# A change to a kernel

A Trainium2 kernel in raw Bass. Each change is traced through the code before it is run; then its result is given, and at the end why.

## The inputs

From the reference program:

~~~python
kernel_name = 'mk_cond_seq_d4_seqx_r8_6e42ae'
~~~

The reference program's inputs, by name, type and shape:

~~~text
x: float32 [32, 32, 256]
itok_B_1_2: int32 [32]
itok_B_17_1546: int32 [32]
_lenS: int32 [32]
L0_cond_W_down: float32 [3, 256, 128]
L0_cond_b_down: float32 [3, 128]
L0_cond_W_up: float32 [3, 128, 256]
L0_cond_b_up: float32 [3, 256]
L0_cond_gamma: float32 [3, 256]
L0_cond_beta: float32 [3, 256]
L1_cond_Wq: float32 [256, 256]
L1_cond_Wk: float32 [256, 256]
L1_cond_Wv: float32 [256, 256]
L1_cond_Wp: float32 [256, 256]
L1_cond_bp: float32 [256]
L1_cond_cW1: float32 [256, 1024]
L1_cond_cb1: float32 [1024]
L1_cond_cW2: float32 [1024, 256]
L1_cond_cb2: float32 [256]
L1_cond_mW1: float32 [512, 1024]
L1_cond_mb1: float32 [1024]
L1_cond_mW2: float32 [1024, 256]
L1_cond_mb2: float32 [256]
L2_cond_W_down: float32 [3, 256, 128]
L2_cond_b_down: float32 [3, 128]
L2_cond_W_up: float32 [3, 128, 256]
L2_cond_b_up: float32 [3, 256]
L2_cond_gamma: float32 [3, 256]
L2_cond_beta: float32 [3, 256]
L3_cond_W_down: float32 [3, 256, 128]
L3_cond_b_down: float32 [3, 128]
L3_cond_W_up: float32 [3, 128, 256]
L3_cond_b_up: float32 [3, 256]
L3_cond_ln_w: float32 [3, 256]
L3_cond_ln_b: float32 [3, 256]
~~~

## The kernel

This version passes the check below. Parts that the changes do not touch are left out, as marked.

~~~python
from contextlib import ExitStack
import concourse.bass as bass
from concourse import mybir
F32 = mybir.dt.float32
F32R = mybir.dt.float32r
I32 = mybir.dt.int32
U32 = mybir.dt.uint32
ALU = mybir.AluOpType
ACT = mybir.ActivationFunctionType
X_AXIS = mybir.AxisListType.X
P = 128
B, S, D = 32, 32, 256
N = B * S
R = 3
KD = D // P
HID = 4 * D
JT = HID // P
HALF = N // 2
G = HALF // P
WB = P // S
CHUNKS = (B + R * (WB - 1)) // WB
POS = B + WB
LN_EPS = 1e-5
SCALE = float(D) ** -0.5
BD, GAMMA0, BETA0, GAMMA2, BETA2 = (0, 1, 2), 3, 5, 7, 9
PER_ROLE = 11
BP = PER_ROLE * R
# ... lines 28 to 97 stand in the diff
    with ExitStack() as ctx:
        at = [(nc.sbuf_base + 31) // 32 * 32]
        def place(name, shape, dt, offset=None):
            size = 4
            for n in shape[1:]:
                size *= n
            size = (size + 31) // 32 * 32
            if offset is None:
                offset = at[0]
                at[0] += size
            return nc.alloc_sbuf_tensor_at(name, shape, dt, offset=offset)
        def sem(name):
            return ctx.enter_context(nc.semaphore(name))
        bank = [ctx.enter_context(nc.psum_tensor(f"bank{b}", [P, 512], F32)) for b in range(8)]
        ident = place("ident", [P, P], F32)
        pos_row = place("pos_row", [P, POS], F32)
# ... lines 114 to 119 stand in the diff
        seq_col = place("seq_col", [P, 1], F32)
# ... lines 121 to 124 left out
        power = place("power", [P, 1], F32)
# ... lines 126 to 141 left out
        chunk_role = place("chunk_role", [P, CHUNKS], F32)
# ... lines 143 to 145 left out
        chunk_role_i = place("chunk_role_i", [P, CHUNKS], I32)
# ... lines 147 to 153 stand in the diff
        role_hot = place("role_hot", [P, CHUNKS, R], F32)
        vec_rows = place("vec_rows", [ROWS, P], F32)
        vecs = place("vecs", [P, ROWS], F32)
        picked = place("picked", [P, PER_ROLE, CHUNKS, R], F32)
        chunk_vecs = place("chunk_vecs", [P, PER_ROLE, CHUNKS], F32)
        target = place("target", [P, KD, POS], F32)
# ... lines 160 to 167 stand in the diff
        zB = [place(f"zB{i}", [P, KD, P], F32) for i in range(XSLOTS)]
        hB = [place(f"hB{i}", [P, P], F32) for i in range(XSLOTS)]
        yB = [place(f"yB{i}", [P, D], F32) for i in range(YSLOTS)]
        statsA = place("statsA", [P, YSLOTS, 6], F32)
        mvA = place("mvA", [P, YSLOTS, 2], F32)
        rstdA = place("rstdA", [P, YSLOTS, 2], F32)
        statsB = place("statsB", [P, YSLOTS, 6], F32)
# ... lines 175 to 199 stand in the diff
        weighed = place("weighed", [P, G, S], F32)
# ... lines 201 to 204 left out
        z = [place(f"z_{x}", [P, KD, HALF], F32R) for x in "hl"]
# ... lines 206 to 222 stand in the diff
        pool_own = sem("pool_own")
# ... lines 224 to 236 stand in the diff
        fold_high = sem("fold_high")
        fold_ready = sem("fold_ready")
        w_high = sem("w_high")
        w_ready = sem("w_ready")
        order_ready = sem("order_ready")
        sumA_ready = sem("sumA_ready")
        sumB_ready = sem("sumB_ready")
# ... lines 244 to 251 stand in the diff
        varA_ready = sem("varA_ready")
        rstdA_ready = sem("rstdA_ready")
        normA_ready = sem("normA_ready")
# ... lines 255 to 262 stand in the diff
        varB_ready = sem("varB_ready")
        rstdB_ready = sem("rstdB_ready")
# ... lines 265 to 283 left out
        outer_ps = sem("outer_ps")
# ... lines 285 to 288 left out
        x2_ready = sem("x2_ready")
# ... lines 290 to 296 stand in the diff
            return a[w][t * 4 * P:(t + 1) * 4 * P, :].rearrange("(k p) n -> p k n", p=P)
# ... lines 298 to 312 left out
        down_w = {0: "L0_cond_W_down", 2: "L2_cond_W_down", 3: "L3_cond_W_down"}
# ... lines 314 to 316 left out
        def _(sp):
# ... lines 318 to 324 left out
            def piece(p):
                slot, _ = filling(p)
                src, view, _ = pieces[p]
                if p == 1:
                    sp.wait_ge(wT_ps, 2)
                elif p == 2:
                    sp.wait_ge(fold_ps, KD)
# ... lines 332 to 391 stand in the diff
            def take(b, done, value):
                if read[b]:
                    pe.wait_ge(*read[b])
                read[b] = (done, value)
            def split_matmul(dst, w, x, first, last):
                pe.matmul(dst, w[0], x[0], start=first, stop=False)
                pe.matmul(dst, w[0], x[1], start=False, stop=False)
# ... lines 399 to 405 stand in the diff
                pe.wait_ge(sorts_ready, 1)
                take(1, order_ready, 1)
                for n in range(2):
                    mm = pe.matmul(bank[1][:, n * POS:(n + 1) * POS], spread[:, n, :], sorts[:, :],
# ... lines 410 to 415 stand in the diff
                    for i in range(KD):
# ... lines 417 to 420 left out
            def fold():
                for n, (left, right) in enumerate((("q", "k"), ("v", None))):
# ... lines 423 to 429 left out
                    mm.then_inc(fold_ps, 1)
# ... lines 431 to 473 stand in the diff
                for m in range(KD):
                    tr = pe.transpose(bank[b][:, m * P:(m + 1) * P], yA[i % YSLOTS][:, m * P:(m + 1) * P], ident[:, :])
                tr.then_inc(normA_T_ps, 1)
# ... lines 477 to 508 left out
            def mix(h):
                pe.wait_ge(tokens_ready, 2 * (h + 1))
                pe.wait_ge(probs_ready, h + 1)
                for m in range(KD):
# ... lines 513 to 516 left out
                    mm.then_inc(mix_ps, 1)
            def attend(h):
                pe.wait_ge(fold_ready, 2)
                pe.wait_ge(z_ready, KD * (h + 1))
# ... lines 521 to 527 stand in the diff
                    pe.wait_ge(ao_ready, KD * (h + 1))
                    w, x = cw1, [(ao[h], k) for k in range(KD)]
                else:
                    pe.wait_ge(w_ready, 8)
# ... lines 532 to 537 left out
            def outer(phase, part=None):
# ... lines 539 to 547 left out
                for k in tiles:
                    pe.wait_ge(g_ready, phase * JT + k + 1)
                    for m in range(KD):
                        mm = split_matmul(bank[m][:, :], [v[:, k, m * P:(m + 1) * P] for v in w],
                                          [v[:, k, :] for v in g], k == 0, k == JT - 1)
# ... lines 553 to 559 stand in the diff
            for name, *args in steps:
                if name in do:
# ... lines 562 to 578 stand in the diff
                act.wait_ge(order_ps, 1)
                act.copy(order[:, :, :].rearrange("p a b -> p (a b)"), bank[1][:, 0:2 * POS]).then_inc(order_ready, 1)
# ... lines 581 to 588 left out
            def load0(c):
                act.wait_ge(xT_ps, c + 1)
                if c >= XSLOTS:
                    act.wait_ge(downA_ps, c - XSLOTS + 1)
                act.copy(xA[c % XSLOTS][:, :, :].rearrange("p k n -> p (k n)"),
                         bank[chain_bank(0, c)][:, 0:D]).then_inc(xA_ready, 1)
            def down(layer, c):
                src = bank[chain_bank(layer, c)][:, D:D + P]
                if layer == 3:
# ... lines 598 to 624 stand in the diff
            def norm2(c):
                act.wait_ge(normA_T_ps, lane_a(2, c) + 1)
                if c >= XSLOTS:
                    act.wait_ge(downB_ps, c - XSLOTS + 1)
                for m in range(KD):
                    ins = act.activation(zB[c % XSLOTS][:, m, :], bank[chain_bank(2, c)][:, m * P:(m + 1) * P],
                                         ACT.Identity, bias=chunk_vecs[:, BETA2 + m, c:c + 1],
                                         scale=chunk_vecs[:, GAMMA2 + m, c:c + 1])
                ins.then_inc(zB_ready, 1)
# ... lines 634 to 656 left out
            def attend(h):
                for m in range(KD):
                    act.wait_ge(attend_ps, KD * h + m + 1)
                    act.activation(ao[h][0][:, m, :], bank[m][:, :], ACT.Identity,
# ... lines 661 to 667 stand in the diff
                    act.wait_ge(g_ready, n - 1)
                act.activation(g_full[n % 2][:, :], bank[b][:, :], ACT.Gelu, bias=bias)
                if phase and j == 0:
                    act.wait_ge(outer_ps, KD * phase)
                act.activation(g[0][:, j, :], bank[b][:, :], ACT.Gelu,
# ... lines 673 to 678 stand in the diff
            do = {"vectors": vectors, "order": find_order, "fold_transpose": fold_transpose, "fold": fold,
# ... lines 680 to 686 left out
        def _(dve):
            own = [0]
            def link(ins):
                own[0] += 1
                ins.then_inc(dve_own, 1)
                dve.wait_ge(dve_own, own[0])
            def find_windows():
                dve.wait_ge(constants, 2)
# ... lines 695 to 700 stand in the diff
                link(dve.tensor_scalar(key_col[:, 0:1], role_col_i[:, 0:1], 0.0, float(R - 1), ALU.max, ALU.min))
# ... lines 702 to 719 left out
                link(dve.tensor_tensor(later[:, :, :], chunk4_row[:, :].unsqueeze(1).to_broadcast([P, 2, CHUNKS]),
# ... lines 721 to 726 stand in the diff
                link(dve.scalar_tensor_tensor(out=start[:, :], in0=later[:, 1, :], scalar=short[:, 1:2],
# ... lines 728 to 734 left out
            def find_order():
                dve.wait_ge(order_ready, 1)
                link(dve.scalar_tensor_tensor(out=reach[:, :, :], in0=reach[:, :, :], scalar=seq_col[:, 0:1],
# ... lines 738 to 744 stand in the diff
                link(dve.tensor_tensor(row_at[:, :], row_at[:, :], valid[:, :], ALU.mult))
                dve.tensor_scalar(row_at_i[:, :], row_at[:, :], spare_col[:, 0:1], None, ALU.add).then_inc(rows_ready, 1)
            def vectors():
                dve.wait_ge(vectors_ready, 1)
# ... lines 749 to 757 stand in the diff
                    ins = dve.tensor_scalar(target[:, m, :], order[:, 1, :], (part_col, part_col2)[m][:, 0:1],
# ... lines 759 to 764 stand in the diff
                                      w[0][:, :, :].rearrange("p k n -> p (k n)").bitcast(F32),
                                      ALU.subtract).then_inc(fold_ready, 1)
            def weights(p):
                slot, fill = filling(p)
# ... lines 769 to 815 stand in the diff
                dve.wait_ge(rstdA_ready, i + 1)
                dve.tensor_scalar(yA[k][:, :], yA[k][:, :], mvA[:, k, 0:1], rstdA[:, k, 1:2],
# ... lines 818 to 824 stand in the diff
                                              op0=ALU.subtract, op1=ALU.mult))
# ... lines 826 to 862 left out
            def attend(h):
                for m in range(KD):
                    dve.wait_ge(ao_high, KD * h + m + 1)
                    dve.scalar_tensor_tensor(out=ao[h][1][:, m, :], in0=bank[m][:, :],
                                             scalar=vecs[:, BP + m:BP + m + 1], in1=ao[h][0][:, m, :].bitcast(F32),
                                             op0=ALU.add, op1=ALU.subtract).then_inc(ao_ready, 1)
            def hidden(phase, j):
                n = phase * JT + j
# ... lines 871 to 876 stand in the diff
# ... lines 877 to 912 left out
        def _(pool):
            own = [0]
            def link(ins):
                own[0] += 1
# ... lines 917 to 922 stand in the diff
# ... lines 923 to 934 left out
# ... lines 935 to 978 stand in the diff
# ... lines 979 to 984 left out
            def outer(phase, part=None):
                if phase < 2:
                    for m in range(KD):
# ... lines 988 to 998 stand in the diff
            for k in range(YSLOTS):
                pool.wait_ge(out_done[k], 16 * len(range(k, CHUNKS, YSLOTS)))
# ... lines 1001 to 1015 left out
~~~

## The check

Each version is built for the chip and then run in the instruction-level simulator with its race detector on. The run must end, and the outputs must be finite and agree with the reference within bounds. A version can fail by a data race, a semaphore race, a deadlock, NaN or inf, wrong values, a read of memory that it has not written, or a refusal by the build. The simulator fills memory that was never written with NaN and refuses most reads of bytes that still belong to an earlier tile. The race detector takes semaphore waits and drains, with what follows from them, as order. Queue order serves between TensorE's matmuls and transposes, except in the row-tile case below; on another engine it does not order a compute instruction's write after an earlier compute instruction's read, whatever the distance. It also counts as data races, when nothing orders them, two engines on one PSUM bank and 32-partition quadrant, reads included; two matmuls from different row tiles of one tiling mode into one bank and quadrant; and two Pool instructions in which different Q7 cores both read or both write the same 16 partitions, the cores being counted from each operand's start partition. A wait on an engine's compute instruction covers its earlier compute instructions. Most reads of SBUF or PSUM bytes last written under another tensor's name are refused, padding included.

## Change 1, to the kernel above

~~~diff
--- before.py
+++ after.py
@@ -28,70 +28,56 @@
 CB1, CB2 = BP + KD, BP + KD + JT
 MB1, MB2 = CB2 + KD, CB2 + KD + JT
 ROWS = MB2 + KD
-XSLOTS, YSLOTS, WSLOTS = 2, 3, 4
+XSLOTS, YSLOTS, WSLOTS, TSLOTS = 3, 4, 4, 6
+DVE_PIECES = 2
 STAGE = 3
 ADAPTER_BANKS = 4
-CHAIN_BANKS = (5, 6, 7, 5, 6, 7, 4, 3, 2, 5)
-RING = (2, 3, 4)
 def plan():
-    steps = [("vectors",), ("order",), ("fold_transpose",), ("fold",)]
+    steps = [("fold_transpose",), ("fold",), ("order",), ("vectors",), ("weights", 0), ("weights", 1),
+             ("weights", 2), ("weights", 3)]
     def tick0(t):
         for name, c in (("norm0", t - 3), ("up", t - 2), ("down", t - 1), ("load0", t)):
             if 0 <= c < CHUNKS:
                 steps.append((name, c) if name in ("norm0", "load0") else (name, 0, c))
-    def chain_tick(t, chunks, every):
-        stages = ("load2", "down2", "up2", "norm2", "down3", "up3", "norm3")
-        for c in chunks:
-            k = t - every * (c - chunks[0])
-            if 0 <= k < len(stages):
-                name = stages[k]
-                if name in ("down2", "up2"):
-                    steps.append((name[:-1], 2, c))
-                elif name in ("down3", "up3"):
-                    steps.append((name[:-1], 3, c))
-                else:
-                    steps.append((name, c))
-    weights = [("weights", p) for p in range(4)]
+    def chain_tick(t, lo, hi):
+        for name, late in (("up2", 1), ("norm3", 3), ("norm2", 1), ("load2", -1), ("down2", 0), ("up3", 2),
+                           ("down3", 1)):
+            c = lo + t - late
+            if lo <= c < hi:
+                steps.append((name[:-1], int(name[-1]), c) if name[:-1] in ("up", "down") else (name, c))
     for t in range(9):
         tick0(t)
-        if t >= 4 and t < 8:
-            steps.append(weights[t - 4])
-    steps += [("tokens", 0), ("project", 0)]
+    steps.extend([("tokens", 0), ("project", 0)])
     tick0(9)
-    steps += [("scores", 0)]
+    steps.extend([("scores", 0)])
     tick0(10)
     tick0(11)
-    steps += [("mix", 0)]
+    steps.extend([("mix", 0)])
     tick0(12)
-    steps += [("tokens", 1), ("project", 1), ("attend", 0), ("scores", 1)]
-    steps += [("hidden", 0, j) for j in range(4)]
-    steps += [("mix", 1), ("tables",)]
-    steps += [("hidden", 0, j) for j in range(4, 6)]
-    steps += [("attend", 1)]
-    steps += [("hidden", 0, j) for j in range(6, 8)]
-    steps += [("weights", 4), ("outer", 0), ("weights", 5)]
+    steps.extend([("tokens", 1), ("project", 1), ("attend", 0), ("scores", 1)])
+    steps.extend([("hidden", 0, j) for j in range(4)])
+    steps.extend([("mix", 1)])
+    steps.extend([("hidden", 0, j) for j in range(4, 6)])
+    steps.extend([("attend", 1)])
+    steps.extend([("hidden", 0, j) for j in range(6, 8)])
+    steps.extend([("weights", 4), ("outer", 0), ("weights", 5)])
     for j in range(JT):
         steps.append(("hidden", 1, j))
         if j in (1, 4):
             steps.append(("weights", 6 + (j == 4)))
-    steps += [("outer", 1), ("weights", 8)]
+    steps.extend([("outer", 1), ("weights", 8)])
     for j in range(JT):
         steps.append(("hidden", 2, j))
         if j == 3:
             steps.append(("weights", 9))
-    steps += [("outer", 2)]
-    first = list(range(4))
+    steps.extend([("outer", 2)])
     for j in range(JT):
+        chain_tick(j - 1, 0, 4)
         steps.append(("hidden", 3, j))
-        chain_tick(j, first, 2)
-    steps += [("outer", 3, 0)]
-    for t in range(JT, 6 + 2 * 3 + 1):
-        chain_tick(t, first, 2)
-        if t - JT + 1 < 4:
-            steps.append(("outer", 3, t - JT + 1))
-    rest = list(range(4, CHUNKS))
-    for t in range(6 + 2 * (len(rest) - 1) + 1):
-        chain_tick(t, rest, 2)
+    for q in range(4):
+        steps.append(("outer", 3, q))
+    for t in range(-1, CHUNKS - 4 + 3):
+        chain_tick(t, 4, CHUNKS)
     return steps
 def build(nc, a, out):
     steps = plan()
@@ -114,6 +100,7 @@
         chunk4_row = place("chunk4_row", [P, CHUNKS], F32)
         role_row = place("role_row", [P, R, B], F32)
         four_row = place("four_row", [P, R, 8], F32)
+        tok_col = place("tok_col", [P, 1], F32)
         role_in = place("role_in", [P, CHUNKS, R], F32)
         part_col = place("part_col", [P, 1], F32)
         part_col2 = place("part_col2", [P, 1], F32)
@@ -147,7 +134,7 @@
         order = place("order", [P, 2, POS], F32)
         reach = place("reach", [P, CHUNKS, POS], F32)
         seq_at = place("seq_at", [P, CHUNKS], F32)
-        seq_at_i = place("seq_at_i", [P, CHUNKS], I32)
+        from_row_i = place("from_row_i", [P, CHUNKS], U32)
         valid = place("valid", [P, CHUNKS], F32)
         row_at = place("row_at", [P, CHUNKS], F32)
         row_at_i = place("row_at_i", [P, CHUNKS], U32)
@@ -160,8 +147,8 @@
         stage = [place(f"stage{i}", [P, HID], F32) for i in range(STAGE)]
         wdA = [place(f"wdA{i}", [P, KD, P], F32) for i in range(WSLOTS)]
         wuA = [place(f"wuA{i}", [P, D], F32) for i in range(WSLOTS)]
-        wdB = [place(f"wdB{i}", [P, KD, P], F32) for i in range(YSLOTS)]
-        wuB = [place(f"wuB{i}", [P, D], F32) for i in range(YSLOTS)]
+        wdB = [place(f"wdB{i}", [P, KD, P], F32) for i in range(WSLOTS)]
+        wuB = [place(f"wuB{i}", [P, D], F32) for i in range(WSLOTS)]
         xA = [place(f"xA{i}", [P, KD, P], F32) for i in range(XSLOTS)]
         hA = [place(f"hA{i}", [P, P], F32) for i in range(XSLOTS)]
         yA = [place(f"yA{i}", [P, D], F32) for i in range(YSLOTS)]
@@ -175,25 +162,28 @@
         mvB = place("mvB", [P, YSLOTS, 2], F32)
         rstdB = place("rstdB", [P, YSLOTS, 2], F32)
         table = {}
-        for name in ("bu2", "gamma2", "beta2", "gamma3", "beta3"):
+        for name in ("gamma3", "beta3"):
             table[name] = place(f"table_{name}", [P, R, D], F32)
+        bu_rows = place("bu_rows", [P, D], F32)
+        bu = [place(f"bu_{x}", [P, D], F32R) for x in "hl"]
+        hot_col = place("hot_col", [P, CHUNKS], F32)
+        hot = place("hot", [P, CHUNKS, P], F32R)
         x1T = place("x1T", [P, KD, POS * S], F32)
         cw1_at = at[0]
         cw1 = [place(f"cw1_{x}", [P, KD, HID], F32R) for x in "hl"]
+        cw2_at = at[0]
         cw2 = [place(f"cw2_{x}", [P, JT, D], F32R) for x in "hl"]
         mw2 = [place(f"mw2_{x}", [P, JT, D], F32R, cw1_at + n * 4 * JT * D) for n, x in enumerate("hl")]
         ao = [[place(f"ao{h}_{x}", [P, KD, HALF], F32R) for x in "hl"] for h in range(2)]
         g = [place(f"g_{x}", [P, JT, HALF], F32R) for x in "hl"]
         g_full = [place(f"g_full{i}", [P, HALF], F32) for i in range(2)]
         early = at[0]
-        for name in ("bu0", "bu3"):
-            table[name] = place(f"table_{name}", [P, R, D], F32)
-        x_tok = [place(f"x_tok{i}", [P, D], F32) for i in range(4)]
+        x_tok = [place(f"x_tok{i}", [P, D], F32) for i in range(TSLOTS)]
+        y_T = place("y_T", [P, KD, HALF], F32, at[0])
         wT = {w: place(f"wT_{w}", [P, KD, D], F32) for w in "qkv"}
         wqk = [place(f"wqk_{x}", [P, KD, D], F32R) for x in "hl"]
         wvp = [place(f"wvp_{x}", [P, KD, D], F32R) for x in "hl"]
         x1 = [place(f"x1_{x}", [P, KD, HALF], F32R) for x in "hl"]
-        y_T = place("y_T", [P, KD, HALF], F32)
         x1_tok = place("x1_tok", [P, G, D], F32)
         probs_T = place("probs_T", [P, G, P], F32)
         dots = place("dots", [P, G, S], F32)
@@ -206,17 +196,22 @@
         early_end = at[0]
         at[0] = early
         mw1 = [place(f"mw1_{x}", [P, 2 * KD, HID], F32R) for x in "hl"]
-        cms = [[place(f"cms{h}_{x}", [P, KD, HALF], F32R) for x in "hl"] for h in range(2)]
+        cms = [[place(f"cms0_{x}", [P, KD, HALF], F32R) for x in "hl"],
+               [place(f"cms1_{x}", [P, KD, HALF], F32R, cw2_at + n * 4 * KD * HALF) for n, x in enumerate("hl")]]
         cms_full = place("cms_full", [P, KD, HALF], F32)
         at[0] = max(at[0], early_end)
         ids_in = sem("ids_in")
         vectors_in = sem("vectors_in")
-        table0_in = sem("table0_in")
         tables_in = sem("tables_in")
         stage_in = [sem(f"stage_in{i}") for i in range(STAGE)]
         wA_in = [sem(f"wA_in{i}") for i in range(WSLOTS)]
-        wB_in = [sem(f"wB_in{i}") for i in range(YSLOTS)]
-        x_in = [sem(f"x_in{i}") for i in range(4)]
+        wB_in = [sem(f"wB_in{i}") for i in range(WSLOTS)]
+        x_in = [sem(f"x_in{i}") for i in range(TSLOTS)]
+        bu_in = sem("bu_in")
+        bu_high = sem("bu_high")
+        bu_ready = sem("bu_ready")
+        hot_col_ready = sem("hot_col_ready")
+        hot_ready = sem("hot_ready")
         out_done = [sem(f"out_done{i}") for i in range(YSLOTS)]
         constants = sem("constants")
         dve_own = sem("dve_own")
@@ -224,13 +219,12 @@
         sorts_ready = sem("sorts_ready")
         order_ps = sem("order_ps")
         chunks_ready = sem("chunks_ready")
-        seqs_ready = sem("seqs_ready")
+        rows_in_ready = sem("rows_in_ready")
         rows_ready = sem("rows_ready")
         vectors_ps = sem("vectors_ps")
         vectors_ready = sem("vectors_ready")
         chunk_vecs_ready = sem("chunk_vecs_ready")
         target_ready = sem("target_ready")
-        beta_ready = sem("beta_ready")
         wT_ps = sem("wT_ps")
         wT_ready = sem("wT_ready")
         fold_ps = sem("fold_ps")
@@ -244,8 +238,9 @@
         dots_copied = sem("dots_copied")
         x2_sum = sem("x2_sum")
         xT_ps = sem("xT_ps")
+        resA_ready = sem("resA_ready")
+        resB_ready = sem("resB_ready")
         xA_ready = sem("xA_ready")
-        resA_ready = sem("resA_ready")
         downA_ps = sem("downA_ps")
         hA_ready = sem("hA_ready")
         upA_ps = sem("upA_ps")
@@ -255,8 +250,6 @@
         normA_T_ps = sem("normA_T_ps")
         x1_window = sem("x1_window")
         zB_ready = sem("zB_ready")
-        resB_half = sem("resB_half")
-        resB_ready = sem("resB_ready")
         downB_ps = sem("downB_ps")
         hB_ready = sem("hB_ready")
         upB_ps = sem("upB_ps")
@@ -290,7 +283,9 @@
         def lane_a(layer, c):
             return c if layer == 0 else CHUNKS + c
         def chain_bank(layer, c):
-            return ADAPTER_BANKS + c % 4 if layer == 0 else CHAIN_BANKS[c]
+            return ADAPTER_BANKS + c % 4
+        def ring_bank(phase, j):
+            return 2 + j % (3 if phase < 2 else 2)
         def rows(w, t):
             return a[w][t * P:(t + 1) * P, :]
         def four_tiles(w, t):
@@ -332,60 +327,45 @@
                 elif p > 2:
                     sp.wait_ge(w_ready, p - STAGE + 1)
                 sp.dma_start(view(slot), src).then_inc(stage_in[slot], 16)
+            role = []
             def adapter_weights(layer, c):
                 if layer == 3:
-                    slot, down, up, done = c % YSLOTS, wdB, wuB, wB_in
-                    if c >= YSLOTS:
-                        sp.wait_ge(upB_ps, c - YSLOTS + 1)
+                    slot, down, up, done = c % WSLOTS, wdB, wuB, wB_in
+                    if c >= WSLOTS:
+                        sp.wait_ge(upB_ps, c - WSLOTS + 1)
                 else:
                     i = lane_a(layer, c)
                     slot, down, up, done = i % WSLOTS, wdA, wuA, wA_in
                     if i >= WSLOTS:
                         sp.wait_ge(upA_ps, i - WSLOTS + 1)
-                r = sp.value_load(chunk_role_i[0:1, c:c + 1], min_val=0, max_val=R - 1)
+                r = role[c]
                 sp.dma_start(down[slot][:, :, :],
-                             a[down_w[layer]].rearrange("r (k p) n -> r p k n", p=P)[bass.ds(r, 1), :, :, :].rearrange("r p k n -> (r p) k n")).then_inc(done[slot], 16)
+                             a[down_w[layer]].rearrange("r (k p) n -> r p k n", p=P)[bass.ds(r, 1), :, :, :]
+                             .rearrange("r p k n -> (r p) k n")).then_inc(done[slot], 16)
                 sp.dma_start(up[slot][:, :],
                              a[up_w[layer]][bass.ds(r, 1), :, :].rearrange("r p n -> (r p) n")).then_inc(done[slot], 16)
-            def tokens_in(c):
-                if c >= 4:
-                    sp.wait_ge(upA_ps, c - 3)
-                    sp.wait_ge(resA_ready, c - 3)
-                for j in range(WB):
-                    b = sp.value_load(seq_at_i[S * j:S * j + 1, c:c + 1], min_val=0, max_val=B - 1)
-                    sp.dma_start(x_tok[c % 4][S * j:S * (j + 1), :],
-                                 a["x"][bass.ds(b, 1), :, :].rearrange("b s d -> (b s) d")).then_inc(x_in[c % 4], 16)
-            def table_in(name, w, done):
-                sp.dma_start(table[name][:, :, :], a[w].partition_broadcast(P)).then_inc(done, 16)
             piece(0)
-            table_in("bu0", "L0_cond_b_up", table0_in)
-            sp.wait_ge(chunks_ready, 1)
-            adapter_weights(0, 0)
-            sp.wait_ge(seqs_ready, 1)
-            tokens_in(0)
-            for c in range(1, 4):
-                tokens_in(c)
-                adapter_weights(0, c)
+            sp.wait_ge(constants, 1)
+            for n, w in enumerate(("L0_cond_b_up", "L2_cond_b_up", "L3_cond_b_up")):
+                sp.dma_start(bu_rows[32 * n:32 * n + R, :], a[w]).then_inc(bu_in, 16)
             piece(1)
             piece(2)
-            for c in range(4, CHUNKS):
-                tokens_in(c)
+            sp.wait_ge(chunks_ready, 1)
+            for c in range(CHUNKS):
+                role.append(sp.value_load(chunk_role_i[0:1, c:c + 1], min_val=0, max_val=R - 1))
                 adapter_weights(0, c)
-                if c == 7:
+                if c == 3:
                     piece(3)
-            for name, w in (("bu2", "L2_cond_b_up"), ("gamma2", "L2_cond_gamma"), ("beta2", "L2_cond_beta"),
-                            ("gamma3", "L3_cond_ln_w"), ("beta3", "L3_cond_ln_b"), ("bu3", "L3_cond_b_up")):
-                table_in(name, w, tables_in)
+            for name, w in (("gamma3", "L3_cond_ln_w"), ("beta3", "L3_cond_ln_b")):
+                sp.dma_start(table[name][:, :, :], a[w].partition_broadcast(P)).then_inc(tables_in, 16)
             for c in range(WSLOTS):
                 adapter_weights(2, c)
-            for c in range(YSLOTS):
                 adapter_weights(3, c)
             for p in range(4, len(pieces)):
                 piece(p)
-            for c in range(YSLOTS, CHUNKS):
+            for c in range(WSLOTS, CHUNKS):
+                adapter_weights(2, c)
                 adapter_weights(3, c)
-                if c + 1 < CHUNKS:
-                    adapter_weights(2, c + 1)
         @block.tensor
         def _(pe):
             read = [None] * 8
@@ -399,7 +379,7 @@
                 return pe.matmul(dst, w[1], x[0], start=False, stop=last)
             def vectors():
                 pe.wait_ge(constants, 1)
-                pe.wait_ge(vectors_in, 16 * 16)
+                pe.wait_ge(vectors_in, 12 * 16)
                 take(0, vectors_ready, 1)
                 pe.transpose(bank[0][:, 0:ROWS], vec_rows[:, :], ident[0:ROWS, 0:ROWS]).then_inc(vectors_ps, 1)
             def find_order():
@@ -410,6 +390,7 @@
                                    start=True, stop=True)
                 mm.then_inc(order_ps, 1)
             def fold_transpose():
+                pe.wait_ge(constants, 1)
                 for n, (slot, half) in enumerate(((0, 0), (0, 1), (1, 0))):
                     pe.wait_ge(stage_in[slot], 32)
                     take(2 + n, wT_ready, n + 1)
@@ -431,43 +412,45 @@
             def load0(c):
                 b = chain_bank(0, c)
                 take(b, x1_window, KD * (c + 1))
-                pe.wait_ge(x_in[c % 4], 16 * WB * (c // 4 + 1))
-                for m in range(KD):
-                    tr = pe.transpose(bank[b][:, m * P:(m + 1) * P], x_tok[c % 4][:, m * P:(m + 1) * P], ident[:, :])
-                tr.then_inc(xT_ps, 1)
-            def load2(c):
-                b = chain_bank(2, c)
-                take(b, sumB_ready, c + 1)
-                i = lane_a(2, c)
-                pe.wait_ge(xA_ready, i + 1)
-                for m in range(KD):
-                    tr = pe.transpose(bank[b][:, m * P:(m + 1) * P], xA[i % XSLOTS][:, m, :], ident[:, :])
+                pe.wait_ge(x_in[c % TSLOTS], 16 * (c // TSLOTS + 1))
+                for m in range(KD):
+                    tr = pe.transpose(bank[b][:, m * P:(m + 1) * P], x_tok[c % TSLOTS][:, m * P:(m + 1) * P], ident[:, :])
                 tr.then_inc(xT_ps, 1)
             def down(layer, c):
-                dst = bank[chain_bank(layer, c)][:, D:D + P]
+                b = chain_bank(layer, c)
                 if layer == 3:
-                    pe.wait_ge(wB_in[c % YSLOTS], 32 * (c // YSLOTS + 1))
+                    pe.wait_ge(wB_in[c % WSLOTS], 32 * (c // WSLOTS + 1))
                     pe.wait_ge(zB_ready, c + 1)
-                    w, x, done = wdB[c % YSLOTS], zB[c % XSLOTS], downB_ps
+                    w, x, done = wdB[c % WSLOTS], zB[c % XSLOTS], downB_ps
                 else:
                     i = lane_a(layer, c)
+                    if layer == 2:
+                        take(b, sumB_ready, c + 1)
                     pe.wait_ge(wA_in[i % WSLOTS], 32 * (i // WSLOTS + 1))
                     pe.wait_ge(xA_ready, i + 1)
-                    if layer == 2:
-                        pe.wait_ge(resA_ready, i + 1)
                     w, x, done = wdA[i % WSLOTS], xA[i % XSLOTS], downA_ps
+                if layer:
+                    for m in range(KD):
+                        pe.transpose(bank[b][:, m * P:(m + 1) * P], x[:, m, :], ident[:, :])
                 for k in range(KD):
-                    mm = pe.matmul(dst, w[:, k, :], x[:, k, :], start=(k == 0), stop=(k == KD - 1))
+                    mm = pe.matmul(bank[b][:, D:D + P], w[:, k, :], x[:, k, :], start=(k == 0), stop=(k == KD - 1))
                 mm.then_inc(done, 1)
             def up(layer, c):
                 dst = bank[chain_bank(layer, c)][:, 0:D]
                 if layer == 3:
-                    pe.wait_ge(hB_ready, c + 1)
-                    pe.matmul(dst, hB[c % XSLOTS][:, :], wuB[c % YSLOTS][:, :], start=True, stop=True).then_inc(upB_ps, 1)
+                    pe.wait_ge(resB_ready, c + 1)
+                    h, w, done = hB[c % XSLOTS], wuB[c % WSLOTS], upB_ps
                 else:
                     i = lane_a(layer, c)
-                    pe.wait_ge(hA_ready, i + 1)
-                    pe.matmul(dst, hA[i % XSLOTS][:, :], wuA[i % WSLOTS][:, :], start=True, stop=True).then_inc(upA_ps, 1)
+                    pe.wait_ge(hA_ready if layer == 0 else resA_ready, c + 1)
+                    h, w, done = hA[i % XSLOTS], wuA[i % WSLOTS], upA_ps
+                if c == 0 and layer == 0:
+                    pe.wait_ge(bu_ready, 1)
+                    pe.wait_ge(hot_ready, 1)
+                lo = 32 * (0, 2, 3).index(layer)
+                pe.matmul(dst, hot[lo:lo + R, c, :], bu[0][lo:lo + R, :], start=True, stop=False)
+                pe.matmul(dst, hot[lo:lo + R, c, :], bu[1][lo:lo + R, :], start=False, stop=False)
+                pe.matmul(dst, h[:, :], w[:, :], start=False, stop=True).then_inc(done, 1)
             def norm(layer, c):
                 b, i = chain_bank(layer, c), lane_a(layer, c)
                 pe.wait_ge(normA_ready, i + 1)
@@ -521,7 +504,7 @@
                 pair(wvp, z, attend_ps, ao_ready, h)
             def hidden(phase, j):
                 h, n = phase % 2, phase * JT + j
-                b = RING[n % len(RING)]
+                b = ring_bank(phase, j)
                 take(b, g_high, n + 1)
                 if phase < 2:
                     pe.wait_ge(w_ready, KD)
@@ -553,7 +536,7 @@
                         if k == JT - 1:
                             mm.then_inc(outer_ps, 1)
             do = {"vectors": vectors, "order": find_order, "fold_transpose": fold_transpose, "fold": fold,
-                  "load0": load0, "load2": load2, "down": down, "up": up,
+                  "load0": load0, "down": down, "up": up,
                   "norm0": lambda c: norm(0, c), "norm2": lambda c: norm(2, c),
                   "tokens": tokens, "project": project, "scores": scores, "mix": mix, "attend": attend,
                   "hidden": hidden, "outer": outer}
@@ -562,17 +545,23 @@
                     do[name](*args)
         @block.scalar
         def _(act):
+            act.wait_ge(ids_in, 48)
             for kind, w in enumerate(("L0_cond_b_down", "L2_cond_b_down", "L3_cond_b_down")):
                 act.dma_start(vec_rows[R * kind:R * (kind + 1), :], a[w]).then_inc(vectors_in, 16)
             for v, w in ((GAMMA0, "L0_cond_gamma"), (BETA0, "L0_cond_beta"), (GAMMA2, "L2_cond_gamma"),
                          (BETA2, "L2_cond_beta")):
-                for m in range(KD):
-                    act.dma_start(vec_rows[R * (v + m):R * (v + m + 1), :],
-                                  a[w][:, m * P:(m + 1) * P]).then_inc(vectors_in, 16)
+                act.dma_start(vec_rows[R * v:R * (v + KD), :],
+                              a[w].rearrange("r (m f) -> (r m) f", f=P)).then_inc(vectors_in, 16)
             for row, w, n in ((BP, "L1_cond_bp", KD), (CB1, "L1_cond_cb1", JT), (CB2, "L1_cond_cb2", KD),
                               (MB1, "L1_cond_mb1", JT), (MB2, "L1_cond_mb2", KD)):
                 act.dma_start(vec_rows[row:row + n, :], a[w].rearrange("(n p) -> n p", p=P)).then_inc(vectors_in, 16)
+            first_tok = []
             def vectors():
+                act.wait_ge(hot_col_ready, 1)
+                act.copy(hot[:, :, :], hot_col[:, :].unsqueeze(2).to_broadcast([P, CHUNKS, P])).then_inc(hot_ready, 1)
+                act.wait_ge(chunks_ready, 1)
+                for c in range(CHUNKS):
+                    first_tok.append(act.value_load(start_tok_i[0:1, c:c + 1], min_val=0, max_val=N))
                 act.wait_ge(vectors_ps, 1)
                 act.copy(vecs[:, :], bank[0][:, 0:ROWS]).then_inc(vectors_ready, 1)
             def find_order():
@@ -598,27 +587,34 @@
                     act.wait_ge(downB_ps, c + 1)
                     if c >= XSLOTS:
                         act.wait_ge(upB_ps, c - XSLOTS + 1)
-                    dst, done = hB[c % XSLOTS], hB_ready
+                    if c >= YSLOTS:
+                        act.wait_ge(out_done[c % YSLOTS], 16 * (c // YSLOTS))
+                    dst, done = hB[c % XSLOTS], None
                 else:
                     i = lane_a(layer, c)
                     act.wait_ge(downA_ps, i + 1)
                     if i >= XSLOTS:
                         act.wait_ge(upA_ps, i - XSLOTS + 1)
-                    dst, done = hA[i % XSLOTS], hA_ready
+                    dst, done = hA[i % XSLOTS], hA_ready if layer == 0 else None
                 if layer == 0 and c == 0:
                     act.wait_ge(chunk_vecs_ready, 1)
-                act.activation(dst[:, :], src, ACT.Gelu,
-                               bias=chunk_vecs[:, BD[(0, 2, 3).index(layer)], c:c + 1]).then_inc(done, 1)
+                ins = act.activation(dst[:, :], src, ACT.Gelu, bias=chunk_vecs[:, BD[(0, 2, 3).index(layer)], c:c + 1])
+                if done is not None:
+                    ins.then_inc(done, 1)
+                if layer:
+                    i, y, done = (c, yB, resB_ready) if layer == 3 else (lane_a(2, c), yA, resA_ready)
+                    if layer == 2:
+                        act.wait_ge(normA_T_ps, i - YSLOTS + 1)
+                    act.copy(y[i % YSLOTS][:, :], bank[chain_bank(layer, c)][:, 0:D]).then_inc(done, 1)
             def norm0(c):
                 act.wait_ge(normA_T_ps, c + 1)
-                lo = act.value_load(start_tok_i[0:1, c:c + 1], min_val=0, max_val=N)
                 if c == 0:
                     act.wait_ge(constants, 2)
                 else:
                     act.wait_ge(x1_window, KD * c)
                 for m in range(KD):
                     src = bank[chain_bank(0, c)][:, m * P:(m + 1) * P]
-                    ins = act.activation(x1T[:, m, bass.ds(lo, P)], src, ACT.Identity,
+                    ins = act.activation(x1T[:, m, bass.ds(first_tok[c], P)], src, ACT.Identity,
                                          bias=chunk_vecs[:, BETA0 + m, c:c + 1],
                                          scale=chunk_vecs[:, GAMMA0 + m, c:c + 1])
                     ins.then_inc(x1_window, 1)
@@ -661,7 +657,7 @@
                                    bias=vecs[:, BP + m:BP + m + 1]).then_inc(ao_high, 1)
             def hidden(phase, j):
                 n = phase * JT + j
-                b = RING[n % len(RING)]
+                b = ring_bank(phase, j)
                 act.wait_ge(hidden_ps, n + 1)
                 bias = vecs[:, (CB1 if phase < 2 else MB1) + j:(CB1 if phase < 2 else MB1) + j + 1]
                 if n >= 2:
@@ -673,6 +669,8 @@
                                bias=bias).then_inc(g_high, 1)
             def outer(phase, part=None):
                 if phase < 2:
+                    if phase:
+                        act.wait_ge(outer_ps, 2 * KD)
                     for m in range(KD):
                         act.wait_ge(cms_full_ready, KD * phase + m + 1)
                         act.copy(cms[phase][0][:, m, :], cms_full[:, m, :]).then_inc(cms_high, 1)
@@ -695,6 +693,8 @@
                 dve.wait_ge(ids_in, 48)
                 link(dve.tensor_scalar(past[:, :], seq_from[:, :], part_col[:, 0:1], None, ALU.is_le))
                 link(dve.tensor_reduce(seq_col[:, :], past[:, :], X_AXIS, ALU.add))
+                dve.scalar_tensor_tensor(out=tok_col[:, :], in0=seq_col[:, :], scalar=-float(S), in1=part_col[:, :],
+                                         op0=ALU.mult, op1=ALU.add)
                 dve.tensor_scalar(tok_spare[:, :], seq_col[:, :], -float(S), -float(N), ALU.mult, ALU.add)
                 dve.tensor_copy(key_col[:, 1:2], role_col_i[:, 1:2])
                 link(dve.tensor_scalar(roles[:, :], roles_i[:, :], 0.0, float(R - 1), ALU.max, ALU.min))
@@ -721,6 +721,8 @@
                                        ends4[:, :].unsqueeze(2).to_broadcast([P, 2, CHUNKS]), ALU.is_ge))
                 link(dve.tensor_tensor(chunk_role[:, :], later[:, 0, :], later[:, 1, :], ALU.add))
                 dve.tensor_copy(chunk_role_i[:, :], chunk_role[:, :])
+                dve.tensor_scalar(hot_col[:, :], chunk_role[:, :], tok_col[:, 0:1], None,
+                                  ALU.is_equal).then_inc(hot_col_ready, 1)
                 dve.tensor_scalar(end[:, :], later[:, 0, :], count[:, 1:2], count[:, 0:1], ALU.mult, ALU.add)
                 link(dve.scalar_tensor_tensor(out=start[:, :], in0=later[:, 0, :], scalar=short[:, 0:1],
                                               in1=chunk4_row[:, :], op0=ALU.mult, op1=ALU.add))
@@ -738,7 +740,8 @@
                                               in1=order[:, 0, :].unsqueeze(1).to_broadcast([P, CHUNKS, POS]),
                                               op0=ALU.is_equal, op1=ALU.mult))
                 link(dve.tensor_reduce(seq_at[:, :], reach[:, :, :], X_AXIS, ALU.add))
-                dve.tensor_copy(seq_at_i[:, :], seq_at[:, :]).then_inc(seqs_ready, 1)
+                dve.tensor_scalar(from_row_i[:, :], seq_at[:, :], float(S), tok_col[:, 0:1],
+                                  ALU.mult, ALU.add).then_inc(rows_in_ready, 1)
                 dve.scalar_tensor_tensor(out=valid[:, :], in0=start[:, :], scalar=seq_col[:, 0:1], in1=end[:, :],
                                          op0=ALU.add, op1=ALU.is_lt)
                 link(dve.tensor_scalar(row_at[:, :], seq_at[:, :], float(S), tok_spare[:, 0:1], ALU.mult, ALU.add))
@@ -749,9 +752,11 @@
                 link(dve.tensor_tensor(role_hot[:, :, :], chunk_role[:, :].unsqueeze(2).to_broadcast([P, CHUNKS, R]),
                                        role_in[:, :, :], ALU.is_equal))
                 for v in range(PER_ROLE):
+                    mine = (vecs[:, R * v:R * (v + 1)] if v in BD else
+                            vecs[:, R * GAMMA0:BP].rearrange("p (v r m) -> p v m r", r=R, m=KD)
+                            [:, (v - GAMMA0) // KD, (v - GAMMA0) % KD, :])
                     ins = dve.tensor_tensor(picked[:, v, :, :], role_hot[:, :, :],
-                                            vecs[:, R * v:R * (v + 1)].unsqueeze(1).to_broadcast([P, CHUNKS, R]),
-                                            ALU.mult)
+                                            mine.unsqueeze(1).to_broadcast([P, CHUNKS, R]), ALU.mult)
                 link(ins)
                 dve.tensor_reduce(chunk_vecs[:, :, :], picked[:, :, :, :], X_AXIS, ALU.add).then_inc(chunk_vecs_ready, 1)
                 for m in range(KD):
@@ -759,6 +764,11 @@
                                             vecs[:, CB2 + m:CB2 + m + 1], ALU.is_equal, ALU.add)
                 ins.then_inc(target_ready, 1)
             def fold():
+                dve.wait_ge(bu_in, 48)
+                dve.tensor_copy(bu[0][0:2 * 32 + R, :], bu_rows[0:2 * 32 + R, :]).then_inc(bu_high, 1)
+                dve.wait_ge(bu_high, 1)
+                dve.tensor_tensor(bu[1][0:2 * 32 + R, :], bu_rows[0:2 * 32 + R, :],
+                                  bu[0][0:2 * 32 + R, :].bitcast(F32), ALU.subtract).then_inc(bu_ready, 1)
                 for n, w in enumerate((wqk, wvp)):
                     dve.wait_ge(fold_high, n + 1)
                     dve.tensor_tensor(w[1][:, :, :].rearrange("p k n -> p (k n)"), bank[5 + n][:, :],
@@ -769,47 +779,39 @@
                 _, view, parts = pieces[p]
                 if p == 4:
                     dve.wait_ge(attend_ps, 2 * KD)
-                    dve.wait_ge(beta_ready, 1)
                 if p == 8:
                     dve.wait_ge(hidden_ps, 2 * JT)
                 dve.wait_ge(stage_in[slot], 16 * fill + (16 if slot < 2 else 0))
                 dve.tensor_copy(parts[0], view(slot)).then_inc(w_high, 1)
-            def moments(y, st, mv, var, k, bank_ap, done, summed, n):
-                dve.tensor_tensor(y, bank_ap, y, ALU.add).then_inc(summed, 1)
+                if p < DVE_PIECES:
+                    dve.wait_ge(w_high, p + 1)
+                    dve.tensor_tensor(parts[1], view(slot), parts[0].bitcast(F32), ALU.subtract).then_inc(w_ready, 1)
+            def moments(y, x, st, mv, k, bank_ap, done, summed, n):
+                dve.tensor_tensor(y, bank_ap, x, ALU.add).then_inc(summed, 1)
                 dve.wait_ge(summed, n + 1)
                 link(dve.bn_stats(st[:, k, :], y))
-                link(dve.bn_aggr(mv[:, k, :], st[:, k, :]))
-                dve.tensor_scalar(var[:, k, 0:1], mv[:, k, 1:2], LN_EPS, None, ALU.add).then_inc(done, 1)
+                dve.bn_aggr(mv[:, k, :], st[:, k, :]).then_inc(done, 1)
+            first_tok, role = [], []
             def load2(c):
                 i = lane_a(2, c)
                 dve.wait_ge(x2_ready, KD if c < 4 else 2 * KD)
                 dve.wait_ge(downA_ps, i - XSLOTS + 1)
-                if c == 0:
-                    dve.wait_ge(tables_in, 6 * 16)
-                lo = dve.value_load(start_tok_i[0:1, c:c + 1], min_val=0, max_val=N)
-                dve.tensor_copy(xA[i % XSLOTS][:, :, :], x1T[:, :, bass.ds(lo, P)]).then_inc(xA_ready, 1)
-                r = dve.value_load(chunk_role_i[0:1, c:c + 1], min_val=0, max_val=R - 1)
-                dve.wait_ge(xT_ps, i + 1)
-                dve.wait_ge(normA_T_ps, i - YSLOTS + 1)
-                if c >= YSLOTS:
-                    dve.wait_ge(resB_half, c - YSLOTS + 1)
-                dve.tensor_tensor(yA[i % YSLOTS][:, :], bank[chain_bank(2, c)][:, 0:D],
-                                  table["bu2"][:, bass.ds(r, 1), :].rearrange("p r n -> p (r n)"),
-                                  ALU.add).then_inc(resA_ready, 1)
+                dve.tensor_copy(xA[i % XSLOTS][:, :, :], x1T[:, :, bass.ds(first_tok[c], P)]).then_inc(xA_ready, 1)
             def up(layer, c):
                 if layer == 3:
                     k = c % YSLOTS
+                    y = yB[k][:, :]
                     dve.wait_ge(upB_ps, c + 1)
-                    dve.wait_ge(resB_ready, c + 1)
-                    moments(yB[k][:, :], statsB, mvB, rstdB, k, bank[chain_bank(3, c)][:, 0:D], varB_ready,
-                            sumB_ready, c)
+                    moments(y, y, statsB, mvB, k, bank[chain_bank(3, c)][:, 0:D], varB_ready, sumB_ready, c)
                 else:
                     i = lane_a(layer, c)
                     k = i % YSLOTS
+                    y = yA[k][:, :]
+                    if layer == 0 and c >= YSLOTS:
+                        dve.wait_ge(normA_T_ps, c - YSLOTS + 1)
                     dve.wait_ge(upA_ps, i + 1)
-                    dve.wait_ge(resA_ready, i + 1)
-                    moments(yA[k][:, :], statsA, mvA, rstdA, k, bank[chain_bank(layer, c)][:, 0:D], varA_ready,
-                            sumA_ready, i)
+                    moments(y, x_tok[c % TSLOTS][:, :] if layer == 0 else y, statsA, mvA, k,
+                            bank[chain_bank(layer, c)][:, 0:D], varA_ready, sumA_ready, i)
             def norm(layer, c):
                 i = lane_a(layer, c)
                 k = i % YSLOTS
@@ -818,7 +820,9 @@
                                   ALU.subtract, ALU.mult).then_inc(normA_ready, 1)
             def norm3(c):
                 k = c % YSLOTS
-                r = dve.value_load(chunk_role_i[0:1, c:c + 1], min_val=0, max_val=R - 1)
+                r = role[c]
+                if c == 0:
+                    dve.wait_ge(tables_in, 2 * 16)
                 dve.wait_ge(rstdB_ready, c + 1)
                 link(dve.scalar_tensor_tensor(out=yB[k][:, :], in0=yB[k][:, :], scalar=mvB[:, k, 0:1],
                                               in1=table["gamma3"][:, bass.ds(r, 1), :].rearrange("p r n -> p (r n)"),
@@ -871,6 +875,10 @@
                 dve.wait_ge(g_high, n + 1)
                 dve.tensor_tensor(g[1][:, j, :], g_full[n % 2][:, :], g[0][:, j, :].bitcast(F32),
                                   ALU.subtract).then_inc(g_ready, 1)
+                if n < CHUNKS:
+                    first_tok.append(dve.value_load(start_tok_i[0:1, n:n + 1], min_val=0, max_val=N))
+                elif n < 2 * CHUNKS:
+                    role.append(dve.value_load(chunk_role_i[0:1, n - CHUNKS:n - CHUNKS + 1], min_val=0, max_val=R - 1))
             def outer(phase, part=None):
                 if part not in (None, 3):
                     return
@@ -917,6 +925,7 @@
                 ins.then_inc(pool_own, 1)
                 pool.wait_ge(pool_own, own[0])
             link(pool.memset(ident[:, :], 0.0))
+            link(pool.memset(bu_rows[:, :], 0.0))
             pool.affine_select(out=ident[:, :], in_=ident[:, :], compare_op=ALU.not_equal, fill=1.0, base=0,
                                pattern=[[-1, P]], channel_multiplier=1).then_inc(constants, 1)
             def iota(dst, pattern, base=0, mult=0):
@@ -935,44 +944,37 @@
             pool.memset(x1T[:, :, N:POS * S], 0.0)
             pool.memset(probs_T[:, :, :], 0.0).then_inc(constants, 1)
             def weights(p):
+                if p < DVE_PIECES:
+                    return
                 slot, _ = filling(p)
                 _, view, parts = pieces[p]
+                if p == DVE_PIECES:
+                    pool.wait_ge(w_ready, p)
                 pool.wait_ge(w_high, p + 1)
                 pool.tensor_tensor(parts[1], view(slot), parts[0].bitcast(F32), ALU.subtract).then_inc(w_ready, 1)
-            def load0(c):
-                if c == 0:
-                    pool.wait_ge(table0_in, 16)
-                    pool.wait_ge(chunks_ready, 1)
-                r = pool.value_load(chunk_role_i[0:1, c:c + 1], min_val=0, max_val=R - 1)
-                pool.wait_ge(x_in[c % 4], 16 * WB * (c // 4 + 1))
-                if c >= YSLOTS:
-                    pool.wait_ge(normA_T_ps, c - YSLOTS + 1)
-                pool.tensor_tensor(yA[c % YSLOTS][:, :], x_tok[c % 4][:, :],
-                                   table["bu0"][:, bass.ds(r, 1), :].rearrange("p r n -> p (r n)"),
-                                   ALU.add).then_inc(resA_ready, 1)
+            def gather(c):
+                if c >= TSLOTS:
+                    pool.wait_ge(sumA_ready, c - TSLOTS + 1)
+                pool.indirect_dma_start(
+                    out=x_tok[c % TSLOTS][:, :], out_offset=None, in_=a["x"].rearrange("b s d -> (b s) d"),
+                    in_offset=bass.IndirectOffsetOnAxis(ap=from_row_i[:, c:c + 1], axis=0)
+                    ).then_inc(x_in[c % TSLOTS], 16)
+            def find_order():
+                pool.wait_ge(rows_in_ready, 1)
+                for c in range(TSLOTS):
+                    gather(c)
+            def rstd(var, mv, k, ready, n, done):
+                pool.wait_ge(ready, n)
+                link(pool.tensor_scalar(var[:, k, 0:1], mv[:, k, 1:2], LN_EPS, None, ALU.add))
+                pool.tensor_tensor(var[:, k, 1:2], var[:, k, 0:1], power[:, :], ALU.pow).then_inc(done, 1)
             def up(layer, c):
                 if layer == 3:
-                    pool.wait_ge(varB_ready, c + 1)
-                    k = c % YSLOTS
-                    pool.tensor_tensor(rstdB[:, k, 1:2], rstdB[:, k, 0:1], power[:, :], ALU.pow).then_inc(rstdB_ready, 1)
+                    rstd(rstdB, mvB, c % YSLOTS, varB_ready, c + 1, rstdB_ready)
                 else:
                     i = lane_a(layer, c)
-                    pool.wait_ge(varA_ready, i + 1)
-                    k = i % YSLOTS
-                    pool.tensor_tensor(rstdA[:, k, 1:2], rstdA[:, k, 0:1], power[:, :], ALU.pow).then_inc(rstdA_ready, 1)
-            def norm2(c):
-                i = lane_a(2, c)
-                r = pool.value_load(chunk_role_i[0:1, c:c + 1], min_val=0, max_val=R - 1)
-                pool.wait_ge(normA_ready, i + 1)
-                if c >= YSLOTS:
-                    pool.wait_ge(out_done[c % YSLOTS], 16 * (c // YSLOTS))
-                pool.tensor_tensor(yB[c % YSLOTS][:, :], yA[i % YSLOTS][:, :],
-                                   table["gamma2"][:, bass.ds(r, 1), :].rearrange("p r n -> p (r n)"),
-                                   ALU.mult).then_inc(resB_half, 1)
-                pool.wait_ge(resB_half, c + 1)
-                pool.tensor_tensor(yB[c % YSLOTS][:, :], yB[c % YSLOTS][:, :],
-                                   table["beta2"][:, bass.ds(r, 1), :].rearrange("p r n -> p (r n)"),
-                                   ALU.add).then_inc(resB_ready, 1)
+                    rstd(rstdA, mvA, i % YSLOTS, varA_ready, i + 1, rstdA_ready)
+                if layer == 0 and c + TSLOTS < CHUNKS:
+                    gather(c + TSLOTS)
             def norm3(c):
                 if c == 0:
                     pool.wait_ge(rows_ready, 1)
@@ -988,11 +990,7 @@
                         pool.wait_ge(cms_full_ready, KD * phase + m + 1)
                         half = x1T[:, m, phase * HALF:(phase + 1) * HALF]
                         pool.tensor_tensor(half, half, cms_full[:, m, :], ALU.add).then_inc(sum_ready, 1)
-            def tables():
-                pool.wait_ge(tables_in, 6 * 16)
-                pool.tensor_tensor(table["beta2"][:, :, :], table["beta2"][:, :, :], table["bu3"][:, :, :],
-                                   ALU.add).then_inc(beta_ready, 1)
-            do = {"tables": tables, "weights": weights, "load0": load0, "up": up, "norm2": norm2, "norm3": norm3, "outer": outer}
+            do = {"order": find_order, "weights": weights, "up": up, "norm3": norm3, "outer": outer}
             for name, *args in steps:
                 if name in do:
                     do[name](*args)
~~~

### Trace

**Step 1: hunks in order.**
- Constants: XSLOTS 2→3, YSLOTS 3→4, TSLOTS 6, DVE_PIECES 2; `CHAIN_BANKS` and `RING` go; `plan()` is reordered.
- SBUF: `tok_col`, `from_row_i`, `bu_rows`, `bu`, `hot_col`, `hot` added; five tables removed; `y_T` laid over `wT`, `cms1` over `cw2`; `wdB`/`wuB` get 4 slots.
- Semaphores: `bu_*`, `hot_*`, `rows_in_ready` added; `table0_in`, `seqs_ready`, `beta_ready`, `resB_half` removed.
- SP: roles loaded once, token loads gone, queue reordered.
- PE: x transposes inside `down`, bias by one-hot matmuls, `load2` gone.
- ACT: 12 vector DMAs, `hot` copy, residual copy into yA/yB, an `outer_ps` wait.
- DVE: `tok_col`, `hot_col`, bias split, two low pieces, `moments` shortened, registers loaded in `hidden`.
- Pool: gathers by indirect DMA, the epsilon add, `norm2`/`load0`/`tables` removed.

**Step 2: vector rows.** DMA count is 3+4+5 = 12, matching `12 * 16`. GAMMA0 fills rows 9..14 in order r*2+m, BETA0 15..20, GAMMA2 21..26, BETA2 27..32, and BP=33. `"p (v r m) -> p v m r"` over columns 9:33 with v=4 gives (0,0) at v=3 and (3,1) at v=10. That undoes the r,m order.

**Step 3: one-hot.** `tok_col` = part - 32*seq_col, so it is r at partitions 32n+r. It is unlinked, but the next `link` waits on a later DVE instruction and covers it before `hot_col` reads it. `chunk_role` was linked just before. `act.copy` into `hot` waits `hot_col_ready`. Rows lo = 0, 32, 64 match `bu_rows[32*n:32*n+R]` for layers 0, 2, 3. The Pool memset of `bu_rows` is linked before the `affine_select` that raises `constants`, and SP waits `constants` 1 before writing. DVE waits `bu_in` 48 and copies partitions 0..66, all written.

**Step 4: is K=3 at partition 32 or 64 legal, and do row tiles clash?** Those starts are allowed row positions. Both bias matmuls of a layer use the same row tile; the third uses all 128 rows, which is another tiling mode. The collision rule names different row tiles of one mode. Two layers' bias matmuls meet in one bank only after semaphore waits on ACT and DVE. The accumulate begins with `start=True` and no other group is open in that bank.

**Step 5: gathers.** `from_row_i` = seq_at*32 + p%32, at most 1023. Pool waits `rows_in_ready`, then fills slots 0..5. `up(0,0)` calls gather(6), waiting `sumA_ready` 1: DVE has read slot 0, and its `upA_ps` wait covers PE's transposes. The last, gather(9), waits 4. PE waits `16 * (c // 6 + 1)`: 16 for c=5, 32 for c=6. Each increment follows the earlier wait.

**Step 6: startup order.** SP: piece 0, bias DMAs, piece 1 after `wT_ps` 2, piece 2 after `fold_ps` 2, then `chunks_ready`, layer-0 weights 0..3 without waits, piece 3 after `w_ready` 1. Could DVE's `weights 3`, now ahead of all ticks, starve? Piece 3 is issued at c==3, before the first `upA_ps` wait at c=4, so no. `w_ready` 1 and 2 come from DVE; Pool waits 2 before adding the third. PE's `fold` precedes `order` and depends on nothing SP issues later. The write of `start_tok_i` is in left-out lines; ACT reads it after `chunks_ready`.

**Step 7: layer 0.** `hA_ready` now rises only in layer 0, so c+1 fits. The yA write for c≥4 waits `normA_T_ps` c-3. PE's up overwrites columns 0:D after xA was copied. The residual comes from `x_tok`.

**Step 8: chain, lane 10+c.** PE tick t: up2(t-1), norm2(t-1), down2(t), up3(t-2), down3(t-1). At t=1: up2(0) needs `resA_ready` 1 from ACT's down2(0) at t=0; norm2(0) needs DVE moments and Pool rstd; down2(1) needs `xA_ready` 12 from load2(1), issued at t=0; down3(0) needs `zB_ready` 1 from ACT norm2(0), ahead of ACT down2(1). No cycle appears. load2(3) waits `downA_ps` 11, which is down2(0). Register lists hold ten entries each after n=19, before load2(0) at n=24.

**Step 9: bank contents.** down2 puts x^T in 0:D and the product in D:D+P; ACT reads both, then raises `resA_ready`; only then does PE up write. DVE reads after `upA_ps`; norm2's transpose waits `normA_ready`; down3 waits `zB_ready`. For c=4, take waits `sumB_ready` 1; bank 4's ring use passes through `g_high`. Hidden phase 3 uses banks 2 and 3, outer uses 0 and 1, so interleaving meets no shared bank.

**Step 10: slots.** yA copy lane 10 waits `normA_T_ps` 7, whose lane 6 shares slot 2. yB c=4 waits `out_done[0]` 16; norm3(0) was queued earlier on Pool. c=8 waits 32, from norm3(4) at relative tick 3, before down3(8) at tick 5. zB and hB wait on downB c-2 and upB c-2.

**Step 11: rstd.** `link` follows the epsilon add; the pow is covered by the next link. Pool's rewrite of slot k follows `varA_ready` i+1, which covers DVE's norm four lanes before. DVE's mv rewrite follows its own `rstdA_ready` wait.

**Step 12: overlays.** `cms1_h` and `cms1_l` take 8192 bytes, all inside `cw2_h`. ACT waits `outer_ps` 4, the last reader in phase 1; DVE's low part follows (its exact line is left out). `y_T` covers `wT_q`,`wT_k` (4096 bytes), read only by fold, before project on PE. The removed `beta_ready` guarded tables no longer there.

**Step 13: SP tail and space.** Adapter(2,3) waits `upA_ps` 10; pieces 4..9 wait `w_ready` 2..7; adapter(2,4) waits 11, which is up2(0), and (3,4) `upB_ps` 1. `tables_in` 32 matches two DMAs. Persistent growth is about 6 KiB, while the overlaid region shrinks by about 8 KiB.

**Step 14: weighing.** No fault followed from the printed lines. The riskiest new access is the ACT copy of the residual into `yA` with PE then overwriting the same PSUM columns; `pe.wait_ge(... resA_ready, c + 1)` closes it. Remaining doubt lies in mixed row-tile accumulation and left-out lines. The forecast is a pass.

Verdict before the run: it passes the check (chance of passing: 77 in 100).

### Result

The version passed the check.

## Why change 1 passed

A near version failed with a data race:

~~~text
RaceCondition: Single-core race (core 0)
READ(start_tok_i_83) without proper synchronization with prior op WRITE(start_tok_i_83) which is DVE instruction #30, but this READ is only synchronized with DVE instructions through #25.
Prior Instruction I-2295 : DVE TensorScalarPtr wait:S[dve_own]>=18 out=[dt.int32@start_tok_i_83_set:[[10, 128], [1, 10]]] in=[dt.float32@start_81_set:[[10, 128], [1, 10]], 32] op0=AluOpType.mult reverse0=False op1=AluOpType.bypass reverse1=False apply_transpose=False is_tensor_scalar_addr=False is_scalar_tensor_tensor=False is_tensor_tensor_scan=False negate_second_output=False  update:S[chunks_ready]++1
[cut]
~~~

From that version to this one:

~~~diff
--- before.py
+++ after.py
@@ -560,4 +560,5 @@
                 act.wait_ge(hot_col_ready, 1)
                 act.copy(hot[:, :, :], hot_col[:, :].unsqueeze(2).to_broadcast([P, CHUNKS, P])).then_inc(hot_ready, 1)
+                act.wait_ge(chunks_ready, 1)
                 for c in range(CHUNKS):
                     first_tok.append(act.value_load(start_tok_i[0:1, c:c + 1], min_val=0, max_val=N))
~~~

The change moves ACT's read of `start_tok_i` from `norm0`, where it followed `act.wait_ge(normA_T_ps, c + 1)`, to the head of `vectors`. There it could most easily have broken: besides the added wait, the only earlier DVE wait printed in that function is `hot_col_ready`, and `hot_col` is computed before `start` and `start_tok_i`. A wait on an engine's compute instruction covers that instruction and its earlier compute instructions, not later ones.

The near version lacked `act.wait_ge(chunks_ready, 1)`. Its message says the read was synchronized with DVE only through #25, while the write of `start_tok_i_83` is DVE #30. That #25 is the `hot_col` instruction is likely, since the message does not name it. The message shows that #30 itself carries `update:S[chunks_ready]++1`, so the added wait orders exactly this write before the ten `act.value_load` calls.

The deciding rule is the check's, that a wait on an engine's compute instruction covers its earlier compute instructions, and so not its later ones, and the message applies it. The Trainium skill's architecture page says that engines run in parallel and synchronize only through semaphores. In the kernel before the change the read in `norm0` stood behind the layer-0 pipeline, whose adapter weights SP loaded only after `sp.wait_ge(chunks_ready, 1)`.

The trace in hindsight. The forecast was right. Step 6 decided the case in one clause: "ACT reads it after `chunks_ready`". It left the writer to left-out lines; the message shows that the writer itself raises `chunks_ready`. Step 14 ranked the `yA` residual copy as the riskiest access and not this read. The per-partition sequence number behind `tok_col` in step 3 and p%32 in step 5, and DVE's low part of `cms1` in step 12, rested on left-out lines. For the check, the pass settles the doubts about mixed row-tile accumulation and left-out lines; on a chip they are not run.

To carry over. When a register load of an on-chip value is moved earlier on its engine, find the instruction that writes that value and check that a wait before the load covers that instruction. A semaphore raised earlier in the same producer function does not.
